# A change to a kernel

A Trainium2 kernel in raw Bass. Each change is traced through the code before it is run; then its result is given, and at the end why.

## The inputs

From the reference program:

~~~python
kernel_name = 'mk_decoder_postln_d1_seqx_r4_3c1b0a'
~~~

The reference program's inputs, by name, type and shape:

~~~text
x: float32 [16, 256, 256]
ctx_1024: float32 [16, 256, 256]
L0_attn_Wq: float32 [256, 256]
L0_attn_bq: float32 [256]
L0_attn_Wk: float32 [256, 256]
L0_attn_bk: float32 [256]
L0_attn_Wv: float32 [256, 256]
L0_attn_bv: float32 [256]
L0_attn_Wo: float32 [256, 256]
L0_attn_bo: float32 [256]
L0_xattn_in_proj_w: float32 [768, 256]
L0_xattn_in_proj_b: float32 [768]
L0_xattn_out_proj_w: float32 [256, 256]
L0_xattn_out_proj_b: float32 [256]
L0_ffn_router_weight: float32 [32, 256]
L0_ffn_router_bias: float32 [32]
L0_ffn_gate_w: float32 [32, 128, 256]
L0_ffn_up_w: float32 [32, 128, 256]
L0_ffn_down_w: float32 [32, 256, 128]
L0_ffn_shared_gate_w: float32 [256, 256]
L0_ffn_shared_up_w: float32 [256, 256]
L0_ffn_shared_down_w: float32 [256, 256]
~~~

## The kernel

This version passes the check below. Parts that the changes do not touch are left out, as marked.

~~~python
import numpy as np
import concourse.bass as bass
from concourse import mybir
from contextlib import ExitStack
import functools
P = 128
D = 256
DK = D // P
S = 256
T = S // P
H, HD = 16, 16
CH = 64
NP = H // 2
E, EI = 32, 128
# ... lines 15 to 18 left out
LN_EPS = 1e-5
BIG = 1e30
RW = D + 2
UNROLL = 8
ROWS = 16
YS = 4
# ... lines 25 to 31 stand in the diff
    "a_v", "a_vo", "a_x1", "a_x1T", "a_x2", "a_x2T", "a_xbT", "a_z", "g_frs", "g_iota", "g_pow1", "g_pow2", "g_rs1",
    "g_rs2", "g_xc", "g_xc2", "ld_cT", "ld_const", "ld_hs", "ld_qk", "ld_vo", "ld_w", "ld_wq", "ld_we", "ld_x", "ld_xT",
    "p_av1", "p_av2", "p_den", "p_down", "p_gu", "p_hbT", "p_k", "p_out2", "p_pTa", "p_pTb", "p_prT", "p_q", "p_rank",
    "p_router", "p_s1", "p_s2", "p_setup", "p_sg", "p_spread", "p_su", "p_sum", "p_tab", "p_vo", "p_x1T", "p_x2T",
    "p_xbT", "p_z", "st_hs", "st_zrow", "v_adr", "v_fve", "v_h1", "v_hb", "v_hb1", "v_hs", "v_key", "v_msel",
    "v_mx", "v_mxa", "v_mxb", "v_nblk", "v_nmr", "v_o", "v_onehot", "v_own", "v_place", "v_r", "v_rden", "v_rep", "v_route",
    "v_setup", "v_sha", "v_shb", "v_sum", "v_tab", "v_ve1", "v_ve2", "v_yb", "v_zrow",
    *(f"{n}{u}" for n in ("ld_f", "st_out") for u in range(STEPS)),
    *(f"{n}{u}" for n in ("st_rowa", "st_rowb") for u in range(2)),
    *(f"ld_row{u}" for u in range(ROWS)), *(f"st_y{u}" for u in range(YS)))
def quarters(rows, full):
    tails = range(E + 1)
    most = 0
    for n4 in tails:
# ... lines 46 to 56 left out
def shapes(nseq):
    n = nseq * S
# ... lines 59 to 61 left out
def slots(nseq):
    _, _, full, groups = shapes(nseq)
# ... lines 64 to 68 left out
def constants(nseq):
    n, region, full, groups = shapes(nseq)
# ... lines 71 to 89 left out
    at, out = 0, {}
    for name, a in zip(("ident", "before", "ones", "headmask", "denmask", "spread", "region", "upto", "number",
                        "part", "part32", "minus", "round", "nowhere"), parts):
        out[name] = (at, a.shape[1])
        at += a.shape[1]
    return out, np.concatenate([a.astype(np.float32) for a in parts], axis=1)
def build(nc, d, out):
    F32, I32 = mybir.dt.float32, mybir.dt.int32
    ALU, ACT, AX = mybir.AluOpType, mybir.ActivationFunctionType, mybir.AxisListType
    nseq = d["x"].shape[0]
    N, REGION, FULL, GROUPS = shapes(nseq)
    CC, _ = constants(nseq)
    TABLE = CC["number"][1]
    SLOTS = slots(nseq)
    BLOCKS = len(SLOTS)
    TILES = N // P
    routed = nc.dram_tensor("routed", (E * REGION, RW), F32).ap()
    y = nc.dram_tensor("y", (TOPK * N + BLOCKS * P, D), F32).ap()
    inner = nc.dram_tensor("inner", (P, nseq * DK * S), F32).ap()
    ctx = ExitStack()
    with ctx:
# ... lines 111 to 117 left out
        def c(name, rows=P):
            at, w = CC[name]
            return const[0:rows, at:at + w]
# ... lines 121 to 149 left out
        zrow = sb("zrow", [P, RW])
# ... lines 151 to 155 left out
        SHARE = E // nseq * 3 * D
        LATE = 3072 // SHARE
        def late(at, n):
            return w_flat[:, (nseq - LATE) * SHARE + at:(nseq - LATE) * SHARE + at + n]
# ... lines 160 to 205 left out
        row = [sa(f"row{u}", [P, TOPK, T, RW]) for u in range(2)]
# ... lines 207 to 239 left out
        rowsb = [sb(f"rowsb{u}", [P, RW]) for u in range(ROWS)]
# ... lines 241 to 249 left out
        hs_sb = sb("hs_sb", [P, nseq, DK, S])
# ... lines 251 to 257 left out
        SEM = {name: sem(name) for name in SEMAPHORES}
        def after(e, semaphore, value):
            if value > 0:
                e.wait_ge(semaphore, value)
# ... lines 262 to 279 left out
        def live(i):
            return 0 <= i < nseq
        def transpose(e, o, i):
            return e.transpose(o, i, ident)
        def pe_setup(e):
            e.wait_ge(SEM["v_zrow"], 1)
            for _ in range(5):
                e.matmul(bank[7][:, 0:D], zrow[:, 0:P], zrow[:, 0:D], start=True, stop=True)
            e.wait_ge(SEM["ld_qk"], 16 * 2)
# ... lines 289 to 301 left out
            e.wait_ge(SEM["ld_vo"], 16)
# ... lines 303 to 307 left out
        def pe_setup_out(e):
            e.wait_ge(SEM["ld_const"], 16 * 5)
            for j, w in enumerate((wo, w_cross[:, :, 3, :])):
                for k in range(DK):
                    e.matmul(bank[2][:, j * D:(j + 1) * D], rep[:, k, 1 + j, :], w[:, k, :],
                             start=k == 0, stop=False)
                m = e.matmul(bank[2][:, j * D:(j + 1) * D], c("ones", 1), bo_rows[:, j, :], start=False, stop=True)
# ... lines 315 to 321 stand in the diff
                                 start=k == 0, stop=k == DK - 1)
            m.then_inc(SEM["p_z"], 1)
        def pe_vo(e, i):
            after(e, SEM["a_v"], i)
            after(e, SEM["v_ve2"], i - 2)
            for t in range(T):
# ... lines 328 to 343 left out
            m.then_inc(SEM["p_prT"], 1)
        def pe_av1(e, i):
            e.wait_ge(SEM["a_prT"], i + 1)
            for t in range(T):
                for u in range(T):
                    m = e.matmul(bank[2][:, t * D:(t + 1) * D], prT[i % 2][:, t, u, :], vo[:, u, :],
# ... lines 350 to 355 stand in the diff
            m.then_inc(SEM["p_x1T"], 1)
        def pe_k(e, i):
            for db in range(DK):
                for k in range(DK):
                    m = e.matmul(bank[1][:, db * S:(db + 1) * S], w_cross[:, k, 1, db * P:(db + 1) * P],
                                 cT[:, k, :, 0:2, :], start=k == 0, stop=k == DK - 1)
            m.then_inc(SEM["p_k"], 1)
        def pe_v(e, i):
            e.wait_ge(SEM["ld_cT"], 16 * (i + 1))
            after(e, SEM["a_vo"], min(i + 1, nseq))
# ... lines 366 to 379 left out
        def pe_scores2(e, i):
            e.wait_ge(SEM["a_q"], i + 1)
            after(e, SEM["v_ve1"], min(i + 2, nseq))
            for t in range(T):
                for hf in range(DK):
                    for a in range(2):
                        for j in range(4):
                            ch, rows = 2 * t + a, slice(32 * j, 32 * j + 32)
                            at = (t * DK + hf) * 2 * CH
                            m = e.matmul(bank[0 + j][a * CH:(a + 1) * CH, at:at + 2 * CH],
                                         qT[rows, hf, ch * CH:(ch + 1) * CH],
                                         kM[i % 2][rows, hf, ch, :, :], start=True, stop=True)
            m.then_inc(SEM["p_s2"], 1)
        def pe_pTa(e, i):
            e.wait_ge(SEM["a_sha"], i + 1)
            after(e, SEM["v_shb"], min(i + 1, nseq))
# ... lines 396 to 407 left out
        def pe_den(e, i):
# ... lines 409 to 411 left out
            for n in range(NP):
                for t in range(T):
                    for a in range(2):
                        group = 32 * (2 * t + a)
                        m = e.matmul(bank[3][group:group + 32, 0:CH],
                                     c("denmask")[:, 62 * a + 30 - 2 * n:62 * a + 62 - 2 * n],
# ... lines 418 to 424 stand in the diff
                for g in range(DK):
                    for a in range(2):
                        at = slice(g * S + t * P + a * CH, g * S + t * P + (a + 1) * CH)
                        for j in range(4):
                            m = e.matmul(bank[6][32 * j:32 * j + 32, at], vM[i % 2][:, t, 4 * g + j, a * 2 * HD:(a + 1) * 2 * HD],
                                         own[t][:, 4 * g + j, a * CH:(a + 1) * CH], start=True, stop=True)
            m.then_inc(SEM["p_av2"], 1)
        def pe_spread(e, i):
            e.wait_ge(SEM["v_rden"], i + 1)
            for t in range(T):
                for a in range(2):
                    for g in range(DK):
                        at = slice(g * S + t * P + a * CH, g * S + t * P + (a + 1) * CH)
                        for j in range(4):
                            dims = (2 * t + a) * D + g * P + 32 * j
                            m = e.matmul(bank[3][32 * j:32 * j + 32, at], c("spread")[:, dims:dims + 32], rden[:, :],
                                         start=True, stop=True)
            m.then_inc(SEM["p_spread"], 1)
        def pe_out2(e, i):
            e.wait_ge(SEM["v_o"], i + 1)
            for t in range(T):
                for k in range(DK):
                    m = e.matmul(bank[6][:, t * D:(t + 1) * D], num[:, k, t * P:(t + 1) * P], w_cross[:, k, 3, :],
                                 start=k == 0, stop=k == DK - 1)
# ... lines 449 to 455 stand in the diff
            m.then_inc(SEM["p_x2T"], 1)
        def pe_router(e, i):
            e.wait_ge(SEM["a_x2T"], i + 1)
            e.wait_ge(SEM["ld_w"], 16 * 3)
            for t in range(T):
                for k in range(DK):
                    m = e.matmul(bank[7][:, t * E:(t + 1) * E], x2T[i % 2][:, k, t * P:(t + 1) * P], w_router[:, k, :],
# ... lines 463 to 478 stand in the diff
                                 x2T[i % 2][:, k, :], start=k == 0, stop=k == DK - 1)
            m.then_inc(SEM["p_su"], 1)
        def pe_rank(e, i):
            e.wait_ge(SEM["v_msel"], i + 1)
            f = lambda a: a[:, :, :].rearrange("p t x -> p (t x)")
            e.matmul(bank[5][:, 0:T * E], c("before"), f(msel), start=True, stop=False)
            m = e.matmul(bank[5][:, 0:T * E], c("ones"), f(macc), start=False, stop=True)
            m.then_inc(SEM["p_rank"], 1)
        def pe_tables(e):
            e.wait_ge(SEM["v_key"], nseq)
            e.wait_ge(SEM["v_hs"], nseq)
# ... lines 490 to 503 left out
            e.wait_ge(SEM["v_adr"], 1)
# ... lines 505 to 509 left out
        def pe_xbT(e, s):
# ... lines 511 to 513 left out
            m.then_inc(SEM["p_xbT"], 1)
        def pe_gu(e, s):
# ... lines 516 to 522 left out
            if kind == "Q":
                e.wait_ge(SEM["ld_wq"], 64 * (g + 1))
            for k in range(DK if kind == "Q" else 0):
                for q in range(4):
                    at = k * P + q * QR
                    m = e.matmul(o[q * QR:(q + 1) * QR, 0:2 * EI], xbT[s % 2][:, at:at + QR],
                                 w_mix[:, q, k * D:(k + 1) * D], start=k == 0, stop=k == DK - 1)
            m.then_inc(SEM["p_gu"], 1)
        def pe_hbT(e, s):
            e.wait_ge(SEM["v_hb"], s + 1)
            transpose(e, bank[2 + s % 4][:, 2 * EI:2 * EI + P], hb[s % 4][:, :]).then_inc(SEM["p_hbT"], 1)
        def pe_down(e, s, w):
            kind, g = SLOTS[s]
            o = bank[6 + s % 2]
            if kind == "F":
                e.wait_ge(SEM["v_hb"], s + 1)
# ... lines 539 to 548 left out
        def part(g, k):
# ... lines 550 to 552 left out
        def sync_out(e):
            for a in range(YS):
                e.wait_ge(SEM[f"st_y{a}"], 16 * ((BLOCKS - 1 - a) // YS + 1))
            for g, (j, n) in enumerate(OUTS):
                u = g % STEPS
                after(e, SEM[f"st_out{u}"], 16 * (g // STEPS))
# ... lines 559 to 561 left out
        def pe_out(e):
# ... lines 563 to 569 left out
            e.wait_ge(SEM["ld_hs"], 16)
# ... lines 571 to 577 left out
            for g in range(len(OUTS)):
# ... lines 579 to 582 left out
                for k in range(2):
                    m = e.matmul(sum_rows(g), ident, part(g, k), start=False, stop=k == 1)
                m.then_inc(SEM["p_sum"], 1)
        def vec_out(e, ch):
            def sums(g):
                u, n = g % STEPS, OUTS[g][1]
                e.wait_ge(SEM[f"ld_f{u}"], 16 * (g // STEPS + 1))
                ch(e.tensor_tensor(part(g, 3), part(g, 2), part(g, 3), ALU.add))
                e.wait_ge(SEM["p_sum"], g + 1)
                e.tensor_tensor(part(g, 3), sum_rows(g), part(g, 3), ALU.add).then_inc(SEM["v_sum"], 1)
# ... lines 593 to 599 left out
                e.tensor_scalar(fve[u][:, 0:n], fag[u][:, 0:n, 1], TOPK * TOPK * LN_EPS, None, ALU.add).then_inc(SEM["v_fve"], 1)
# ... lines 601 to 610 left out
        def pool_out(e):
            for g, (j, n) in enumerate(OUTS):
                u = g % STEPS
                e.wait_ge(SEM["v_fve"], g + 1)
# ... lines 615 to 623 left out
                e.wait_ge(SEM["a_norm"], g + 1)
                e.dma_start(out[j * P:(j + n) * P, :].rearrange("(t p) d -> p t d", p=P), f4[u][:, 0, 0:n, :])\
                    .then_inc(SEM[f"st_out{u}"], 16)
            for u in range(STEPS):
                e.wait_ge(SEM[f"st_out{u}"], 16 * ((len(OUTS) - 1 - u) // STEPS + 1))
        @blk.tensor
# ... lines 630 to 658 stand in the diff
                    pe_x1T(e, t - 1)
                if live(t - 2):
                    pe_pTb(e, t - 2)
                if live(t):
                    pe_k(e, t)
                if live(t):
# ... lines 665 to 668 left out
                    if t == 0:
                        e.wait_ge(SEM["v_setup"], 4)
                    pe_av1(e, t)
                if live(t - 2):
                    pe_av2(e, t - 2)
                if live(t - 2):
# ... lines 675 to 682 stand in the diff
            e.wait_ge(SEM["ld_we"], 16 * nseq)
            e.wait_ge(SEM["v_tab"], 1)
            w = values(mybir.EngineType.PE, 1, 0)
            pe_xbT(e, 0)
            pe_xbT(e, 1)
            pe_gu(e, 0)
# ... lines 689 to 704 left out
        def act_z(e, i):
            e.wait_ge(SEM["p_z"], i + 1)
# ... lines 707 to 717 left out
        def act_v(e, i):
            for t in range(T):
                for hh in range(2):
                    for a in range(2):
                        rows = slice((a ^ hh) * CH, ((a ^ hh) + 1) * CH)
                        at = (2 * a + hh) * HD
                        m = e.activation(vM[i % 2][rows, t, :, at:at + HD],
# ... lines 725 to 727 left out
        def act_vo(e, i):
            e.wait_ge(SEM["p_vo"], i + 1)
            e.wait_ge(SEM["v_r"], i + 1)
            for t in range(T):
                m = e.activation(vo[:, t, :], bank[(6, 4)[t]][:, 0:D], ACT.Copy)
            m.then_inc(SEM["a_vo"], 1)
        def act_tanh(e, i):
            e.wait_ge(SEM["p_s1"], i + 1)
            for t in range(T):
                e.activation(t12[:, 0, t, :], bank[5][:, t * S:(t + 1) * S], ACT.Tanh, scale=0.5, bias=r_half[i % 2][:, t:t + 1])
                m = e.activation(t12[:, 1, t, :], bank[5][:, t * S:(t + 1) * S], ACT.Tanh, bias=r_sb[i % 2][:, t:t + 1])
            m.then_inc(SEM["a_tanh"], 1)
# ... lines 740 to 751 left out
        def act_x2T(e, i):
            e.wait_ge(SEM["p_x2T"], i + 1)
            copy(e, x2T[i % 2][:, :, :].rearrange("p a b -> p (a b)"), bank[7][:, :], "a_x2T")
# ... lines 755 to 759 left out
        def act_sha(e, i):
            e.wait_ge(SEM["v_sha"], i + 1)
            f = sha[:, :, :].rearrange("p j x -> p (j x)")
            e.activation(f, f, ACT.Exp, scale=HD ** -0.5).then_inc(SEM["a_sha"], 1)
        def act_shb(e, i):
            f = shb[:, :, :].rearrange("p j x -> p (j x)")
            e.activation(f, f, ACT.Exp, scale=HD ** -0.5).then_inc(SEM["a_shb"], 1)
        def act_pTa(e, i):
            e.wait_ge(SEM["p_pTa"], i + 1)
            m = e.activation(sha[:, :, :].rearrange("p (h j) x -> p h (j x)", h=DK), banks[:, 1:3, :], ACT.Copy)
# ... lines 770 to 776 left out
        def act_norm1(e, i):
# ... lines 778 to 781 left out
            m.then_inc(SEM["a_x1"], 1)
        def act_row(e, i):
            after(e, SEM[f"st_rowa{i % 2}"], 16 * TOPK * (i // 2))
            after(e, SEM[f"st_rowb{i % 2}"], 16 * TOPK * (i // 2))
            e.activation(row[i % 2][:, :, :, 0:D],
                         x2[i % 2][:, :, :].rearrange("p (k t) d -> p k t d", k=1).to_broadcast([P, TOPK, T, D]), ACT.Copy)\
                .then_inc(SEM["a_row"], 1)
        def act_norm2(e, i):
            e.wait_ge(SEM["g_rs2"], i + 1)
            for t in range(T):
                m = e.activation(x2[i % 2][:, t, :], xc2[i % 2][:, t, :], ACT.Identity, scale=rs2[i % 2][:, t:t + 1],
                                 bias=nmr2[i % 2][:, t:t + 1])
            m.then_inc(SEM["a_x2"], 1)
        def act_sc(e, i):
            e.wait_ge(SEM["p_router"], i + 1)
            e.activation(sc[:, :, :].rearrange("p a b -> p (a b)"), bank[7][:, 0:T * E], ACT.Tanh, scale=0.5)\
                .then_inc(SEM["a_sc"], 1)
        def act_gates(e, i):
            e.wait_ge(SEM["p_sg"], i + 1)
            after(e, SEM["st_hs"], 16 * (i - 1))
            e.activation(hs[i % 2][:, :, :].rearrange("p a b -> p (a b)"), bank[6][:, :], ACT.Tanh, scale=0.5)\
                .then_inc(SEM["a_hg"], 1)
        def act_xbT(e, s):
            e.wait_ge(SEM["p_xbT"], s + 1)
            copy(e, xbT[s % 2][:, :], bank[s % 2][:, 0:D], "a_xbT")
        def act_gb(e, s):
            e.wait_ge(SEM["p_gu"], s + 1)
            e.activation(gb[s % 4][:, :], bank[2 + s % 4][:, 0:EI], ACT.Tanh, scale=0.5).then_inc(SEM["a_gb"], 1)
        def act_hbT(e, s):
# ... lines 811 to 815 left out
            if kind == "F":
                if n % UNROLL == 0:
                    w.update(values(mybir.EngineType.Activation, 1, n))
                e.activation(wgu[s % WG][:, :], w_flat[:, bass.ds(w.pop(n), DK * D)], ACT.Copy)
        @blk.scalar
        def _(e):
# ... lines 822 to 864 stand in the diff
                    act_v(e, t)
            e.wait_ge(SEM["v_tab"], 1)
            e.wait_ge(SEM["ld_we"], 16 * nseq)
            w = {}
            act_wgu(e, 0, w)
            act_xbT(e, 0)
# ... lines 871 to 915 left out
        def vec_x1(e, i, ch):
            e.wait_ge(SEM["p_av1"], i + 1)
            e.wait_ge(SEM["g_xc"], i + 1)
# ... lines 919 to 924 left out
        def vec_mxa(e, i, ch):
            e.wait_ge(SEM["p_s2"], i + 1)
            m = e.tensor_reduce(mxa[:, :, :], banks[:, 0:4, 0:4 * CH].rearrange("p j (a b) -> p j a b", b=CH), AX.X, ALU.max)
            m.then_inc(SEM["v_mxa"], 1)
        def vec_sha(e, i, ch):
            e.wait_ge(SEM["v_mxa"], i + 1)
            most = mxa[:, :, :].rearrange("p j (c o) -> p j c o", o=1).to_broadcast([P, 4, 4, CH])
# ... lines 932 to 937 left out
        def vec_shb(e, i, ch):
            e.wait_ge(SEM["v_mxb"], i + 1)
            most = mxb[i % 2][:, :, :].rearrange("p j (c o) -> p j c o", o=1).to_broadcast([P, 4, 4, CH])
# ... lines 941 to 951 left out
        def vec_x2(e, i, ch):
            e.wait_ge(SEM["p_out2"], i + 1)
            e.wait_ge(SEM["g_xc2"], i + 1)
            f = xc2[i % 2][:, :, :].rearrange("p a b -> p (a b)")
            ch(e.tensor_tensor(f, bank[6][:, :], f, ALU.add))
            stats(e, ch, st2, ag2, neg2[i % 2], ve2[i % 2], "v_ve2", xc2[i % 2])
        def vec_route(e, i, ch):
            e.wait_ge(SEM["a_sc"], i + 1)
            ch(e.tensor_scalar(sc[:, :, :], sc[:, :, :], 0.5, 0.5, ALU.mult, ALU.add))
            rb = bias_router[:, :].rearrange("p (a b) -> p a b", a=1).to_broadcast([P, T, E])
            ch(e.tensor_tensor(sfc[:, :, :], sc[:, :, :], rb, ALU.add))
            for t in range(T):
                for g in range(GRP):
                    m = e.max(g8[:, t, g, :], sfc[:, t, g * GE:(g + 1) * GE])
            ch(m)
            ch(e.tensor_tensor(gs[:, :, 0:GRP], g8[:, :, :, 0], g8[:, :, :, 1], ALU.add))
            for t in range(T):
                m = e.max(gm[:, t, :], gs[:, t, :])
            ch(m)
            ch(e.tensor_copy(gv[:, :, 0:TOPG], gm[:, :, 0:TOPG]))
            for t in range(T):
                m = e.match_replace(gr[:, t, :], gv[:, t, :], gs[:, t, :], BIG)
            ch(m)
            ch(e.tensor_scalar(gsel[:, :, :], gr[:, :, 0:GRP], BIG, None, ALU.is_ge))
            for t in range(T):
                m = e.tensor_tensor(tmp[:, t, 0:E].rearrange("p (a b) -> p a b", a=GRP),
                                    sfc[:, t, :].rearrange("p (a b) -> p a b", a=GRP),
                                    gsel[:, t, :].rearrange("p (a b) -> p a b", b=1).to_broadcast([P, GRP, GE]),
                                    ALU.mult)
            ch(m)
            ch(e.tensor_scalar(tmp[:, :, 0:E], tmp[:, :, 0:E], 0.0, None, ALU.add))
            for t in range(T):
                m = e.max(em[:, t, :], tmp[:, t, 0:E])
            ch(m)
            ch(e.tensor_copy(ev[:, :, 0:TOPK], em[:, :, 0:TOPK]))
            for t in range(T):
                m = e.match_replace(er[:, t, :], ev[:, t, :], tmp[:, t, :], BIG)
            m.then_inc(SEM["v_route"], 1)
        def vec_choice(e, i, ch):
            e.wait_ge(SEM["v_route"], i + 1)
            ch(e.tensor_scalar(msel[:, :, :], er[:, :, 0:E], BIG, None, ALU.is_ge))
            for t in range(1, T):
                ch(e.tensor_tensor(macc[:, t, :], macc[:, t - 1, :], msel[:, t - 1, :], ALU.add))
            ch(e.tensor_tensor(wraw[:, :, :], sc[:, :, :], msel[:, :, :], ALU.mult))
            ch(e.tensor_reduce(wsum[:, :], wraw[:, :, :], AX.X, ALU.add))
            ch(e.tensor_scalar(wsum[:, :], wsum[:, :], 1e-20, None, ALU.add))
            ch(e.reciprocal(wsum[:, :], wsum[:, :]))
            for t in range(T):
                m = e.tensor_scalar(wraw[:, t, :], wraw[:, t, :], wsum[:, t:t + 1], 0.5 * TOPK * ROUTE_SCALE,
                                    ALU.mult, ALU.mult)
            m.then_inc(SEM["v_msel"], 1)
        def vec_hs1(e, i, ch):
            e.wait_ge(SEM["a_hg"], i + 1)
            f = hs[i % 2][:, :, :].rearrange("p a b -> p (a b)")
            e.scalar_tensor_tensor(f, f, 1.0, bank[6][:, :], ALU.add, ALU.mult).then_inc(SEM["v_h1"], 1)
        def vec_hs2(e, i, ch):
            e.wait_ge(SEM["p_su"], i + 1)
            f = hs[i % 2][:, :, :].rearrange("p a b -> p (a b)")
            e.scalar_tensor_tensor(f, f, 0.5 * TOPK, bank[7][:, :], ALU.mult, ALU.mult).then_inc(SEM["v_hs"], 1)
        def vec_key(e, i, ch):
            e.wait_ge(SEM["p_rank"], i + 1)
            rank = bank[5][:, 0:T * E].rearrange("p (a b) -> p a b", a=T)
            start = c("region").rearrange("p (a b) -> p a b", a=1).to_broadcast([P, T, E])
            ch(e.tensor_tensor(key[:, :, :], rank, start, ALU.add))
            ch(e.tensor_tensor(macc[:, 0, :], macc[:, T - 1, :], msel[:, T - 1, :], ALU.add))
            ch(e.tensor_tensor(key[:, :, :], key[:, :, :], msel[:, :, :], ALU.mult))
            for t in range(T):
                m = e.max(slot[:, t, :], key[:, t, :])
            ch(m)
            ch(e.tensor_tensor(mine[:, :, :, :],
                               key[:, :, :].rearrange("p t (k x) -> p t k x", k=1).to_broadcast([P, T, TOPK, E]),
                               slot[:, :, 0:TOPK].rearrange("p t (k x) -> p t k x", x=1).to_broadcast([P, T, TOPK, E]),
                               ALU.is_equal))
            ch(e.tensor_tensor(mine[:, :, :, :], mine[:, :, :, :],
                               wraw[:, :, :].rearrange("p t (k x) -> p t k x", k=1).to_broadcast([P, T, TOPK, E]),
                               ALU.mult))
            after(e, SEM[f"st_rowa{i % 2}"], 16 * TOPK * (i // 2))
            after(e, SEM[f"st_rowb{i % 2}"], 16 * TOPK * (i // 2))
            e.wait_ge(SEM["a_row"], i + 1)
            e.tensor_scalar(idx[i % 2][:, :, :], slot[:, :, 0:TOPK], -1.0, None, ALU.add)
            e.tensor_scalar(row[i % 2][:, :, :, D + 1].bitcast(I32), row[i % 2][:, :, :, D + 1].bitcast(I32), float(2 * T), None,
                            ALU.add)
            e.tensor_reduce(row[i % 2][:, :, :, D].rearrange("p k t -> p t k"), mine[:, :, :, :], AX.X, ALU.add)\
                .then_inc(SEM["v_key"], 1)
        def vec_tables(e, ch):
# ... lines 1037 to 1074 left out
            e.tensor_scalar(tab_i[:, 0, :], tab[:, 0, :], float(P), None, ALU.add).then_inc(SEM["v_adr"], 1)
            e.tensor_scalar(tab_i[:, 1, :], tab[:, 1, :], float(3 * D), None, ALU.mult).then_inc(SEM["v_tab"], 1)
            e.wait_ge(SEM["p_tab"], 5)
            e.scalar_tensor_tensor(away[:, full], bank[7][:, full], c("part")[:, 0:1], c("nowhere")[:, full],
# ... lines 1079 to 1081 left out
        def vec_hb(e, s):
            e.wait_ge(SEM["a_gb"], s + 1)
            e.scalar_tensor_tensor(hb1[s % 2][:, :], gb[s % 4][:, :], 1.0, bank[2 + s % 4][:, 0:EI],
                                   ALU.add, ALU.mult).then_inc(SEM["v_hb1"], 1)
            e.wait_ge(SEM["v_hb1"], s + 1)
            e.tensor_tensor(hb[s % 4][:, :], hb1[s % 2][:, :], bank[2 + s % 4][:, EI:2 * EI], ALU.mult)\
                .then_inc(SEM["v_hb"], 1)
        def vec_idx(e, s):
            kind, n = SLOTS[s]
            at = n if kind == "F" else FULL + n
            e.wait_ge(SEM[f"ld_row{s % ROWS}"], loads(s))
            e.tensor_tensor(idcol[s % ROWS][:, :], rowsb[s % ROWS][:, D + 1:RW].bitcast(I32), away[:, at:at + 1],
                            ALU.max)
        def vec_yb(e, s):
            e.wait_ge(SEM["p_down"], s + 1)
            after(e, SEM[f"st_y{s % YS}"], 16 * (s // YS))
# ... lines 1098 to 1100 left out
        def _(e):
            ch = Own(e, "v_own")
            e.memset(zrow[:, :], 0.0).then_inc(SEM["v_zrow"], 1)
# ... lines 1104 to 1113 left out
            e.wait_ge(SEM["ld_qk"], 16 * 2)
            for k in range(DK):
                for j, b in enumerate((b_attn[:, k, 0:1], b_attn[:, k, 2:3], b_attn[:, k, 3:4])):
                    m = e.tensor_scalar(rep[:, k, j, :], zrow[:, 0:P], b, None, ALU.add)
# ... lines 1118 to 1120 left out
                m = e.tensor_copy(g_qk[:, db, :], bank[4 * db][:, 0:D])
            m.then_inc(SEM["v_setup"], 1)
            for db in range(DK):
                e.tensor_copy(g_vo[:, db, D:D + 1], bank[4 * db][:, D:D + 1])
            e.wait_ge(SEM["p_setup"], 2)
            e.tensor_copy(g_bias[:, :, 0], bank[1][:, 0:DK]).then_inc(SEM["v_setup"], 1)
# ... lines 1127 to 1133 stand in the diff
                    vec_sha(e, t - 2, ch)
                if live(t - 2):
                    vec_mxb(e, t - 2, ch)
                if live(t):
                    vec_r(e, t, ch)
                if live(t - 2):
                    vec_shb(e, t - 2, ch)
                if t == 0:
# ... lines 1142 to 1146 left out
                    e.wait_ge(SEM["ld_const"], 16 * 5)
                    for k in range(DK):
                        for hh in range(2):
                            m = e.tensor_scalar(bk_masked[:, k, hh:hh + 1], c("headmask")[:, hh:hh + 1],
                                                b_cross[:, k, 1:2], None, ALU.mult)
                if live(t):
                    vec_th(e, t, ch)
                    if t == 0:
# ... lines 1155 to 1176 stand in the diff
            for s in range(2):
                vec_idx(e, s)
            vec_hb(e, 0)
            for s in range(BLOCKS):
                if s + 1 < BLOCKS:
                    vec_hb(e, s + 1)
# ... lines 1183 to 1186 left out
        def pool_xc(e, i):
            e.wait_ge(SEM["ld_x"], 16 * (i + 1))
            after(e, SEM["a_x1"], i)
            for t in range(T):
                m = e.tensor_tensor(xc[:, t, :], x_sb[:, t, :], c_out[:, 0, :], ALU.add)
            m.then_inc(SEM["g_xc"], 1)
# ... lines 1193 to 1197 left out
        def pool_rs2(e, i):
            e.wait_ge(SEM["v_ve2"], i + 1)
            e.tensor_tensor(rs2[i % 2][:, :], ve2[i % 2][:, :], half_neg[:, :], ALU.pow).then_inc(SEM["g_pow2"], 1)
            e.wait_ge(SEM["g_pow2"], i + 1)
            e.tensor_tensor(nmr2[i % 2][:, :], neg2[i % 2][:, :], rs2[i % 2][:, :], ALU.mult).then_inc(SEM["g_rs2"], 1)
        def pool_xc2(e, i):
            for t in range(T):
                m = e.tensor_tensor(xc2[i % 2][:, t, :], x1[i % 2][:, t, :], c_out[:, 1, :], ALU.add)
# ... lines 1206 to 1217 stand in the diff
        @blk.gpsimd
# ... lines 1219 to 1235 stand in the diff
                e.wait_ge(SEM["v_yb"], n + 1)
                e.indirect_dma_start(y, bass.IndirectOffsetOnAxis(ap=idcol[n % ROWS][:, :], axis=0), yb[n % YS][:, :],
                                     None).then_inc(SEM[f"st_y{n % YS}"], 16)
            pool_out(e)
        @blk.sync
        def _(e):
            def load_xT(e, i):
                after(e, SEM["p_s1"], i)
                e.dma_start(xT[:, :, :], d["xT"][bass.ds(i, 1), :, :].rearrange("a p (k s) -> p (a k) s", k=DK))\
                    .then_inc(SEM["ld_xT"], 16)
            def load_x(e, i):
                after(e, SEM["g_xc"], i)
                e.dma_start(x_sb[:, :, :], d["x"][bass.ds(i, 1), :, :].rearrange("a (t p) d -> p (a t) d", p=P))\
                    .then_inc(SEM["ld_x"], 16)
            def load_c(e, i):
                after(e, SEM["p_k"], i)
                e.dma_start(cT[:, :, :, :, :].rearrange("p k t a s -> p (k t a s)"),
                            d["ctxT"][bass.ds(i, 1), :, :].rearrange("a p s -> p (a s)"))\
                    .then_inc(SEM["ld_cT"], 16)
            def store_hs(e, i):
                e.wait_ge(SEM["v_hs"], i + 1)
# ... lines 1257 to 1273 stand in the diff
            e.dma_start(wa[:, :, 2 * D + 1:], d["w_attn"][:, :, 2 * D + 1:]).then_inc(SEM["ld_vo"], 16)
            e.dma_start(const[:, :], d["const"]).then_inc(SEM["ld_const"], 16)
            e.dma_start(b_cross[:, :, :], d["b_cross"]).then_inc(SEM["ld_const"], 16)
            e.dma_start(bo_rows[:, :, :], d["bo_rows"]).then_inc(SEM["ld_const"], 16)
            e.dma_start(w_cross[:, :, :, :], d["w_cross"]).then_inc(SEM["ld_const"], 16)
            e.dma_start(bias_router[:, :], d["bias_router"]).then_inc(SEM["ld_const"], 16)
            load_c(e, 0)
            load_x(e, 0)
# ... lines 1282 to 1302 stand in the diff
                e.wait_ge(SEM[f"st_rowb{u}"], 16 * TOPK * nseq // 2)
            def load_wq(g, q):
                if q == 0 and g == 0:
                    e.wait_ge(SEM["v_tab"], 1)
                if q == 0 and g % 2 == 0:
                    wanted.update(values(mybir.EngineType.SP, 1, FULL + 4 * g))
                if q == 0 and g > 0:
                    e.wait_ge(SEM["p_down"], SLOTS.index(("Q", g - 1)) + 1)
                at = wanted.pop(FULL + 4 * g + q)
                e.dma_start(w_mix[:, q, :], d["w_expert"].rearrange("p e n -> p (e n)")[:, bass.ds(at, 3 * D)])                    .then_inc(SEM["ld_wq"], 16)
            at, wanted = {}, {}
            for s, (kind, n) in enumerate(SLOTS):
                if kind == "F" and n % UNROLL == 0:
                    at.update(values(mybir.EngineType.SP, 0, n))
                if kind == "Q" and n % 2 == 0:
                    at.update(values(mybir.EngineType.SP, 0, FULL + 4 * n))
                if s >= ROWS:
                    e.wait_ge(SEM[f"st_y{s % YS}"], 16 * ((s - ROWS) // YS + 1))
                if kind == "F":
                    e.dma_start(rowsb[s % ROWS][:, :], routed[bass.ds(at.pop(n), P), :])\
                        .then_inc(SEM[f"ld_row{s % ROWS}"], 16)
                else:
                    for q, a in enumerate(quarter(n)):
                        e.dma_start(rowsb[s % ROWS][q * QR:(q + 1) * QR, :], routed[bass.ds(at.pop(a), QR), :])\
                            .then_inc(SEM[f"ld_row{s % ROWS}"], 16)
                for q in range(4):
                    if s > q and SLOTS[s - 1 - q][0] == "Q":
                        load_wq(SLOTS[s - 1 - q][1], q)
                if s == ROWS:
                    e.wait_ge(SEM["st_hs"], 16 * nseq)
                    e.dma_start(hs_sb[:, :, :, :].rearrange("p i k s -> p (i k s)"), inner[:, :]).then_inc(SEM["ld_hs"], 16)
            sync_out(e)
_SHARED = ("w_attn", "b_attn", "b_cross", "bo_rows", "w_cross", "bias_router", "w_router", "w_shared_in",
           "w_shared_out", "w_expert")
def layouts(i):
    f = lambda n: np.asarray(i[n])
    rows = lambda w: w.reshape(DK, P, *w.shape[1:]).swapaxes(0, 1)
    x, ctx = f("x"), f("ctx_1024")
    cols = lambda a: a.transpose(0, 2, 1).reshape(-1, DK, P, S).transpose(0, 2, 1, 3).reshape(-1, P, DK * S)
# ... lines 1342 to 1375 left out
~~~

## The check

Each version is built for the chip and then run in the instruction-level simulator with its race detector on. The run must end, and the outputs must be finite and agree with the reference within bounds. A version can fail by a data race, a semaphore race, a deadlock, NaN or inf, wrong values, a read of memory that it has not written, or a refusal by the build. The simulator fills memory that was never written with NaN and refuses most reads of bytes that still belong to an earlier tile.

## Change 1, to the kernel above

~~~diff
--- before.py
+++ after.py
@@ -25,7 +25,6 @@
 FT = 2
 STEPS = 12
 QR = P // 4
-ZERO = (4, 5, 6, 7)
 VW = 2 * 2 * HD
 SEMAPHORES = (
     "a_gb", "a_hbT", "a_hg", "a_norm", "a_num", "a_pTb", "a_pr", "a_prT", "a_q", "a_row", "a_sc", "a_sha", "a_shb", "a_tanh",
@@ -315,7 +314,7 @@
             m.then_inc(SEM["p_setup"], 1)
         def pe_z(e, i):
             e.wait_ge(SEM["ld_xT"], 16 * (i + 1))
-            after(e, SEM["v_key"], i - 4)
+            after(e, SEM["v_key"], i - 3)
             for db in range(DK):
                 for k in range(DK):
                     m = e.matmul(bank[5][:, db * S:(db + 1) * S], g_qk[:, k, db * P:(db + 1) * P], xT[:, k, :],
@@ -350,6 +349,7 @@
                                  start=u == 0, stop=u == T - 1)
             m.then_inc(SEM["p_av1"], 1)
         def pe_x1T(e, i):
+            e.wait_ge(SEM["a_x1"], i + 1)
             for k in range(DK):
                 for t in range(T):
                     m = transpose(e, bank[0][:, k * S + t * P:k * S + (t + 1) * P], x1[i % 2][:, t, k * P:(k + 1) * P])
@@ -418,7 +418,7 @@
                                      own[t][:, n, a * CH:(a + 1) * CH], start=n == 0, stop=n == NP - 1)
             m.then_inc(SEM["p_den"], 1)
         def pe_av2(e, i):
-            after(e, SEM["v_h1"], i - 1)
+            after(e, SEM["v_h1"], i)
             own = (sha[:, :, :].rearrange("p j x -> p (j x)").rearrange("p (n q) -> p n q", q=P),
                    shb[:, :, :].rearrange("p j x -> p (j x)").rearrange("p (n q) -> p n q", q=P))
             for t in range(T):
@@ -449,7 +449,7 @@
             m.then_inc(SEM["p_out2"], 1)
         def pe_x2T(e, i):
             e.wait_ge(SEM["a_x2"], i + 1)
-            after(e, SEM["v_hs"], i - 1)
+            after(e, SEM["v_hs"], i)
             for k in range(DK):
                 for t in range(T):
                     m = transpose(e, bank[7][:, k * S + t * P:k * S + (t + 1) * P], x2[i % 2][:, t, k * P:(k + 1) * P])
@@ -463,16 +463,14 @@
                                  start=k == 0, stop=k == DK - 1)
             m.then_inc(SEM["p_router"], 1)
         def pe_gate(e, i):
-            after(e, SEM["a_vo"], min(i + 5, nseq))
-            after(e, SEM["v_ve2"], min(i + 2, nseq))
+            after(e, SEM["a_vo"], min(i + 4, nseq))
             for b in range(DK):
                 for k in range(DK):
                     m = e.matmul(bank[6][:, b * S:(b + 1) * S], w_shared_in[:, k, 0 * P + b * P:1 * P + b * P],
                                  x2T[i % 2][:, k, :], start=k == 0, stop=k == DK - 1)
             m.then_inc(SEM["p_sg"], 1)
         def pe_up(e, i):
-            after(e, SEM["a_sc"], min(i + 2, nseq))
-            after(e, SEM["v_hs"], i)
+            e.wait_ge(SEM["a_sc"], i + 1)
             for b in range(DK):
                 for k in range(DK):
                     m = e.matmul(bank[7][:, b * S:(b + 1) * S], w_shared_in[:, k, 2 * P + b * P:3 * P + b * P],
@@ -630,29 +628,29 @@
         def _(e):
             pe_setup(e)
             e.wait_ge(SEM["v_setup"], 1)
-            for t in range(nseq + 6):
+            for t in range(nseq + 5):
                 if live(t - 2):
                     pe_scores2(e, t - 2)
-                if live(t - 4):
-                    pe_x2T(e, t - 4)
                 if live(t):
                     pe_z(e, t)
-                if live(t - 4):
-                    pe_router(e, t - 4)
                 if live(t):
                     if t == 0:
                         e.wait_ge(SEM["v_setup"], 3)
                     pe_vo(e, t)
+                if live(t - 3):
+                    pe_x2T(e, t - 3)
                 if live(t):
                     pe_scores1(e, t)
                     if t == 0:
                         pe_setup_out(e)
-                if live(t - 5):
-                    pe_up(e, t - 5)
+                if live(t - 3):
+                    pe_router(e, t - 3)
                 if live(t - 2):
                     pe_pTa(e, t - 2)
-                if live(t - 4):
-                    pe_gate(e, t - 4)
+                if live(t - 3):
+                    pe_gate(e, t - 3)
+                if live(t - 3):
+                    pe_up(e, t - 3)
                 if live(t):
                     pe_v(e, t)
                 if live(t - 1):
@@ -675,8 +673,8 @@
                     pe_spread(e, t - 2)
                 if live(t - 1):
                     pe_q(e, t - 1)
-                if live(t - 4):
-                    pe_rank(e, t - 4)
+                if live(t - 3):
+                    pe_rank(e, t - 3)
                 if live(t - 2):
                     pe_out2(e, t - 2)
             pe_tables(e)
@@ -822,43 +820,43 @@
             e.wait_ge(SEM["v_zrow"], 1)
             e.activation(t12[:, 0, 0, 0:1], zrow[:, 0:1], ACT.Tanh)
             e.wait_ge(SEM["v_setup"], 2)
-            for t in range(nseq + 6):
-                if live(t - 4):
-                    act_x2T(e, t - 4)
+            for t in range(nseq + 5):
                 if live(t):
                     act_z(e, t)
-                if live(t - 4):
-                    act_sc(e, t - 4)
+                if live(t - 3):
+                    act_norm2(e, t - 3)
+                if live(t - 2):
+                    act_sha(e, t - 2)
+                if live(t - 3):
+                    act_x2T(e, t - 3)
+                if live(t):
+                    act_vo(e, t)
+                if live(t):
+                    act_tanh(e, t)
+                if live(t - 3):
+                    act_sc(e, t - 3)
+                if live(t - 2):
+                    act_pTa(e, t - 2)
+                if live(t - 2):
+                    act_shb(e, t - 2)
                 if live(t - 1):
                     act_norm1(e, t - 1)
-                if live(t - 2):
-                    act_sha(e, t - 2)
-                if live(t):
-                    act_vo(e, t)
-                if live(t):
-                    act_tanh(e, t)
-                if live(t - 2):
-                    act_pTa(e, t - 2)
-                if live(t - 2):
-                    act_shb(e, t - 2)
                 if live(t):
                     act_pr(e, t)
-                if live(t - 4):
-                    act_gates(e, t - 4)
+                if live(t - 3):
+                    act_gates(e, t - 3)
                 if live(t - 2):
                     act_pTb(e, t - 2)
                 if live(t - 1):
                     act_x1T(e, t - 1)
                 if live(t):
                     act_prT(e, t)
-                if live(t - 4):
-                    act_row(e, t - 4)
+                if live(t - 3):
+                    act_row(e, t - 3)
                 if live(t - 2):
                     act_num(e, t - 2)
                 if live(t):
                     act_k(e, t)
-                if live(t - 3):
-                    act_norm2(e, t - 3)
                 if live(t - 1):
                     act_q(e, t - 1)
                 if live(t):
@@ -1127,7 +1125,7 @@
             e.wait_ge(SEM["p_setup"], 3)
             e.tensor_copy(g_vo[:, :, 0:D], bank[3][:, :].rearrange("p (a b) -> p a b", a=DK))
             e.tensor_copy(c_bqbk[:, :], bank[2][:, 0:1]).then_inc(SEM["v_setup"], 1)
-            for t in range(nseq + 6):
+            for t in range(nseq + 5):
                 if live(t - 2):
                     vec_mxa(e, t - 2, ch)
                 if live(t - 2):
@@ -1155,22 +1153,22 @@
                         e.wait_ge(SEM["p_setup"], 4)
                         e.tensor_copy(c_out[:, :, :].rearrange("p a b -> p (a b)"), bank[2][:, :])\
                             .then_inc(SEM["v_setup"], 1)
-                if live(t - 4):
-                    vec_route(e, t - 4, ch)
-                if live(t - 4):
-                    vec_hs1(e, t - 4, ch)
-                if live(t - 4):
-                    vec_choice(e, t - 4, ch)
+                if live(t - 3):
+                    vec_route(e, t - 3, ch)
+                if live(t - 3):
+                    vec_hs1(e, t - 3, ch)
+                if live(t - 3):
+                    vec_choice(e, t - 3, ch)
                 if live(t - 2):
                     vec_rden(e, t - 2, ch)
                 if live(t):
                     vec_x1(e, t, ch)
                 if live(t - 2):
                     vec_o(e, t - 2, ch)
-                if live(t - 5):
-                    vec_hs2(e, t - 5, ch)
-                if live(t - 4):
-                    vec_key(e, t - 4, ch)
+                if live(t - 3):
+                    vec_hs2(e, t - 3, ch)
+                if live(t - 3):
+                    vec_key(e, t - 3, ch)
                 if live(t - 2):
                     vec_x2(e, t - 2, ch)
             vec_tables(e, ch)
@@ -1206,12 +1204,12 @@
             m.then_inc(SEM["g_xc2"], 1)
         def pool_scattera(e, i):
             e.wait_ge(SEM["v_key"], i + 1)
-            after(e, SEM["p_s2"], min(i + 4, nseq))
+            after(e, SEM["p_s2"], min(i + 3, nseq))
             for k in range(TOPK):
                 e.indirect_dma_start(routed, bass.IndirectOffsetOnAxis(ap=idx[i % 2][:, 0, k:k + 1], axis=0),
                                      row[i % 2][:, k, 0, :], None).then_inc(SEM[f"st_rowa{i % 2}"], 16)
         def pool_scatterb(e, i):
-            after(e, SEM["p_s2"], min(i + 5, nseq))
+            after(e, SEM["p_s2"], min(i + 4, nseq))
             for k in range(TOPK):
                 e.indirect_dma_start(routed, bass.IndirectOffsetOnAxis(ap=idx[i % 2][:, 1, k:k + 1], axis=0),
                                      row[i % 2][:, k, 1, :], None).then_inc(SEM[f"st_rowb{i % 2}"], 16)
@@ -1219,17 +1217,17 @@
         def _(e):
             e.iota(dest_id[:, :, :], [[N, TOPK], [1, T]], base=-2 * T, channel_multiplier=TILES).then_inc(SEM["g_iota"], 1)
             e.wait_ge(SEM["v_setup"], 4)
-            for t in range(nseq + 6):
-                if live(t - 6):
-                    pool_scatterb(e, t - 6)
+            for t in range(nseq + 5):
+                if live(t - 3):
+                    pool_rs2(e, t - 3)
                 if live(t - 5):
-                    pool_scattera(e, t - 5)
+                    pool_scatterb(e, t - 5)
+                if live(t - 4):
+                    pool_scattera(e, t - 4)
                 if live(t):
                     pool_xc(e, t)
                 if live(t - 2):
                     pool_xc2(e, t - 2)
-                if live(t - 3):
-                    pool_rs2(e, t - 3)
                 if live(t):
                     pool_rs1(e, t)
             for n in range(BLOCKS):
@@ -1257,17 +1255,16 @@
                 e.dma_start(inner[:, i * DK * S:(i + 1) * DK * S], hs[i % 2][:, :, :].rearrange("p k s -> p (k s)"))\
                     .then_inc(SEM["st_hs"], 16)
             def load_rest(e, i):
-                if i in ZERO:
-                    part = E // len(ZERO)
-                    at = ZERO.index(i) * part
-                    e.dma_start(routed.rearrange("(e r) w -> r e w", e=E)[0:P, at:at + part, :],
-                                zrow[:, :].rearrange("p (e w) -> p e w", e=1).to_broadcast([P, part, RW]))\
-                        .then_inc(SEM["st_zrow"], 16)
                 if i == nseq - LATE:
                     e.wait_ge(SEM["p_s2"], nseq)
                 e.dma_start(w_flat[:, bass.ds(i * SHARE, SHARE)],
                             d["w_expert"].rearrange("p e n -> p (e n)")[:, bass.ds(i * SHARE, SHARE)])\
                     .then_inc(SEM["ld_we"], 16)
+            def store_zero(e, i):
+                part = E // nseq
+                e.dma_start(routed.rearrange("(e r) w -> r e w", e=E)[0:P, i * part:(i + 1) * part, :],
+                            zrow[:, :].rearrange("p (e w) -> p e w", e=1).to_broadcast([P, part, RW]))\
+                    .then_inc(SEM["st_zrow"], 16)
             e.dma_start(wa[:, :, 0:2 * D + 1], d["w_attn"][:, :, 0:2 * D + 1]).then_inc(SEM["ld_qk"], 16)
             e.dma_start(b_attn[:, :, :], d["b_attn"]).then_inc(SEM["ld_qk"], 16)
             load_xT(e, 0)
@@ -1282,21 +1279,23 @@
             e.dma_start(w_router[:, :, :], d["w_router"]).then_inc(SEM["ld_w"], 16)
             e.dma_start(w_shared_in[:, :, :], d["w_shared_in"]).then_inc(SEM["ld_w"], 16)
             e.dma_start(w_shared_out[:, :, :], d["w_shared_out"]).then_inc(SEM["ld_w"], 16)
-            for t in range(nseq + 6):
+            for t in range(nseq + 5):
                 if live(t) and t > 0:
                     load_xT(e, t)
                 if live(t) and t > 0:
                     load_x(e, t)
+                if live(t - 2):
+                    store_zero(e, t - 2)
                 if live(t) and t > 0:
                     load_c(e, t)
-                if live(t - 6):
-                    store_hs(e, t - 6)
+                if live(t - 4):
+                    store_hs(e, t - 4)
                 if 0 < t <= nseq - LATE:
                     load_rest(e, t - 1)
                 if nseq < t <= nseq + LATE:
                     load_rest(e, t - 1 - LATE)
             e.wait_ge(SEM["v_adr"], 1)
-            e.wait_ge(SEM["st_zrow"], 16 * len(ZERO))
+            e.wait_ge(SEM["st_zrow"], 16 * nseq)
             for u in range(2):
                 e.wait_ge(SEM[f"st_rowa{u}"], 16 * TOPK * nseq // 2)
             for u in range(2):
~~~

### Trace

1. Hunks in order.
 - `ZERO` is removed.
 - `pe_z` waits `v_key` at i-3 instead of i-4 (bank 5).
 - `pe_x1T` gains a wait on `a_x1` (bank 0).
 - `pe_av2` waits `v_h1` at i (bank 6); `pe_x2T` waits `v_hs` at i (bank 7).
 - `pe_gate` waits `a_vo` at i+4 and loses its `v_ve2` wait (bank 6).
 - `pe_up` waits `a_sc` at i+1 and loses its `v_hs` wait (bank 7).
 - The PE, ACT, DVE, Pool and sync loops shrink to `nseq + 5`. The router and shared-expert stage moves from t-4/t-5 to t-3. `act_norm1` moves later, `act_norm2` and `pool_rs2` move earlier.
 - The scatters move to t-4/t-5, with `p_s2` thresholds i+3 and i+4.
 - `store_zero` (DRAM `routed`, `st_zrow`) replaces the zeroing inside `load_rest`; the final wait becomes `16 * nseq`.
 - `store_hs` moves from t-6 to t-4 (`hs`, `inner`, `st_hs`).

2. Bank 5. `pe_z(t)` waits `v_key` >= t-3, so `key(t-4)`, run at t-1, has read the rank. First real case: t=4 needs `v_key` >= 1, given by `key(0)` at t=3. In the tail `rank(t-3)` waits `v_msel` of `choice(t-3)`, which follows `key(t-4)` on DVE. `ch(e.tensor_tensor(key[:, :, :], rank, start, ALU.add))` closes that read.

3. `pe_x1T(t-1)` now waits `a_x1` >= t. ACT reaches `act_norm1(t-1)` after `act_shb(t-2)`. The printed PE work needed before that (`scores1`, `router`, `pTa` and what PE issues ahead of them) sits ahead of `pe_x1T`, and `g_rs1` comes from Pool trip t-1. No cycle appears.

4. Bank 6 without the `v_ve2` wait. `out2(t-3)` is read by `vec_x2(t-3)` at t-1. While t < nseq, `pe_vo(t)` has `after(e, SEM["v_ve2"], i - 2)`, that is t-2, which covers it. In the tail there is no `pe_vo`. There `pe_x2T(t-3)` waits `a_x2` >= t-2, which follows `g_rs2`, which follows `v_ve2` >= t-2. `act_vo(t)` is covered by `a_vo` >= t+1. `pe_av2(t-2)` waits `v_h1` >= t-2, so `hs1(t-3)` has finished with the bank.

5. Bank 7. `pe_x2T(t-3)` waits `v_hs` >= t-3, so `hs2(t-4)` is done; `pe_router` waits `a_x2T`; `pe_up` waits `a_sc` >= t-2. Each reader finishes before the next writer. `sc` is also safe: `choice(t-4)` precedes `hs2(t-4)` on DVE, and `router(t-3)` sits behind that `v_hs` wait.

6. Does `vec_hs2(t-3)` read `hs` before `vec_hs1(t-3)` has landed? Its only printed wait is `p_su`, and `pe_up` now precedes `pe_av2`, so `p_su` no longer carries `v_h1`. Between them `vec_choice(t-3)` issues operations through `ch`. The body of `Own` is left out, but its use on dependent pairs such as the repeated `wsum` updates shows a wait on completion. Operations issued through `ch` after hs1 on the FIFO Vector queue have completed before hs2, and hs1 with them, in trip nseq+2 as well.

7. Pool. At t: rs2(t-3), scatterb(t-5), scattera(t-4), xc(t), xc2(t-2), rs1(t).
 - `xc(t)` waits `a_x1` >= t, and ACT passes `norm2(t-3)` before that; rs2(t-3) is first on Pool, so there is no cycle.
 - `pool_xc2` has no wait of its own. At t=nseq+1 xc is not live, but `scattera(nseq-3)` waits `p_s2` >= min(nseq, nseq) = nseq, which follows `a_q(nseq-1)` and so the x1 work. xc2's reader `norm2(t-4)` ran on ACT at t-1, before `act_q(t-2)`.
 - `act_row(t-3)` needs scatters of t-5. Both are issued by Pool trip t without needing that row. Semaphores are split by parity, and the next user of a parity needs the next row. Closed.

8. `store_zero`: trips t=2..nseq+1, `E // nseq` experts each, together all of E, and `16 * nseq` matches. Is `zrow` written first? Sync has passed `after(e, SEM["p_s1"], i)` at t=1, and `pe_setup` begins with `e.wait_ge(SEM["v_zrow"], 1)`. The start constants for scattered rows are left out. The zeroed rows `0:P` are unchanged, and the old stores also ran beside scatters, so this places no new overlap on the page.

9. Loop ends. `scatterb(nseq-1)` is at t=nseq+4, the last trip; `store_hs(nseq-1)` is at nseq+3. `LATE` trips fit: nseq=8 gives 1, nseq=16 gives 2.

10. `st_hs` is one semaphore over two `hs` slots. `act_gates(i)` has `after(e, SEM["st_hs"], 16 * (i - 1))`, meaning stores 0..i-2. Can store i-1 already be raising it?
 Before: `gates(i)` ran at t=i+4, while `hs2(i-1)` ran on DVE at that same t, after `hs1(i)`, which waits `a_hg` from `gates(i)`. `store_hs(i-1)` waits `v_hs` >= i, so it could not be issued until `gates(i)` had passed its wait.
 Now: `gates(i)` runs at ACT trip i+3. `hs2(i-1)` runs at DVE trip i+2, one trip earlier, and `store_hs(i-1)` is issued in sync trip i+3.

11. Concrete trip, i=2, t=5. `gates(2)` waits `st_hs` >= 16 and means store 0. Sync issues store 0 at t=4 after `v_hs` >= 1. At t=5 sync waits `p_s1` >= 5, `g_xc` >= 5 and `p_k` >= 5, all from trip 4, then `v_hs` >= 2 from `hs2(1)`, also trip 4, then issues store 1. None of these follows `gates(2)`, and none waits for store 0 to complete. `gates(1)` had threshold 0, so it waited for nothing.

12. Could the sync queue itself order the two? The Trainium skill's DMA page says completion is not FIFO per issuing engine, and that two DMAs in flight sharing one semaphore let a wait pass before the earlier one has landed. So such a count can be a mixture of two stores' increments, unless ACT already knows that the counted store has landed. `act_gates` would then overwrite a slot of `hs` while its store may still be reading it. At the last, i=nseq-1, the wait is for 224, with stores 13 and 14, and no `load_xT` follows them on sync.

13. Weighing. Banks, buffers and loop bounds close on printed waits, and no cycle was found. The one open place is `st_hs`: different increments can meet the wait at `act_gates`, likely first at i=2. Its consequence on `hs` is a data race, but the semaphore ambiguity is what comes first. The forecast is a semaphore race. The remaining doubt is whether the detector treats stores on one queue as ordered.

Verdict before the run: it fails with a semaphore race (chance of passing: 27 in 100).

### Result

The version failed with a semaphore race.

~~~text
SemaphoreRace: Activation (I-7405) waits for semaphore $167 st_hs >= 192, which can be met by SP (I-14156) (incremented it to 192) and also by SP (I-14159) (incremented it to 208): on hardware the wait may pass after either.
~~~

## Trying a fix

Steps 10 to 12 found it. Here 16 * (i - 1) = 192 gives i = 13 in `act_gates`: stores 0 to 11 make 192, store 12 makes 208. A store must wait for its predecessors' increments; waiting in `store_hs` keeps the moved trip and needs no new semaphore.

~~~diff
--- before.py
+++ after.py
@@ -1252,4 +1252,5 @@
                     .then_inc(SEM["ld_cT"], 16)
             def store_hs(e, i):
+                after(e, SEM["st_hs"], 16 * i)
                 e.wait_ge(SEM["v_hs"], i + 1)
                 e.dma_start(inner[:, i * DK * S:(i + 1) * DK * S], hs[i % 2][:, :, :].rearrange("p k s -> p (k s)"))\
~~~

Store i is issued only once stores 0 to i-1 have brought `st_hs` to 16 * i, so every increment beyond the count of `act_gates` follows the increments it counted. The awaited stores are already issued on sync, so the wait adds no cycle, and all counts stay. The remaining risk is a second fault hidden by the first, such as the order of `vec_hs1` and `vec_hs2` on `hs`, which rests on the left-out `Own`. Chance of passing: 85 in 100.

The patched version passed the check.

The pass confirms that making each `hs` store wait for its predecessors cures the `st_hs` ambiguity with the moved trips kept; the patched version was not run on a chip. "A store must wait for its predecessors' increments" is too strong: one semaphore per `hs` slot, in `store_hs`, in `act_gates` and in the wait before `hs_sb` is loaded, would also separate the counts. The patch gives up overlap between consecutive stores and holds later sync work behind that wait.

## Why change 1 failed

A wait for a count is safe against an uncounted increment ordered after the wait, or after the increments it counted. For the wait of `gates(13)`, store 12 is ordered after neither: `hs2(12)` now runs a trip before that gate, and nothing in `store_hs` waits for store 11. The message names these two increments, and by the Trainium skill's DMA page completion is not FIFO per issuing engine. Before the change `hs1(i)`, through `a_hg`, put store i-1 behind the gate's wait. By the same page a chip is exposed: `gates(13)` may overwrite `hs[1]` while store 11 reads it (not run).

The trace in hindsight. The forecast was right, and by the reported cause. Steps 10 to 12 decided it. Step 13 put it "first at i=2", while the reported wait is at i=13. The doubt whether stores on one queue count as ordered is settled for this wait: the checker does not treat the increments of stores 11 and 12 as ordered. Step 6 rested on the left-out `Own`. Step 8 left the scatter start constants open. The patched version leaves both places as they are and passes in the simulator.

To carry over. When a change moves stores that share one semaphore, or moves a wait for a count of it, check every increment that the wait does not count: it must be ordered after the wait, or after the increments that the wait counted, unless the waiting engine already knows that the counted ones have landed.
